# A change to a kernel

A Trainium2 kernel in raw Bass. Each change is traced through the code before it is run; then its result is given, and at the end why.

## The inputs

The reference program's inputs, by name, type and shape:

~~~text
x: float32 [2, 512, 128]
ctx_768: float32 [2, 154, 96]
g_xattn: float32 [1]
g_ffn: float32 [1]
L0_xattn_Wq: float32 [128, 128]
L0_xattn_bq: float32 [128]
L0_xattn_Wk: float32 [96, 128]
L0_xattn_bk: float32 [128]
L0_xattn_Wv: float32 [96, 128]
L0_xattn_bv: float32 [128]
L0_xattn_Wo: float32 [128, 128]
L0_xattn_bo: float32 [128]
L0_ffn_gate_w: float32 [128, 8]
L0_ffn_w1: float32 [8, 128, 512]
L0_ffn_b1: float32 [8, 512]
L0_ffn_w2: float32 [8, 512, 128]
L0_ffn_b2: float32 [8, 128]
~~~

## The kernel

This version passes the check below. Parts that the changes do not touch are left out, as marked.

~~~python
from contextlib import ExitStack
import concourse.bass as bass
from concourse import mybir
F32 = mybir.dt.float32
BF16 = mybir.dt.bfloat16
I32 = mybir.dt.int32
ALU = mybir.AluOpType
ACT = mybir.ActivationFunctionType
AX = mybir.AxisListType
P = 128
NB, NQ, C = 2, 512, 128
NK, CK = 154, 96
H, D = 16, 8
T = NB * NQ // P
TB = NQ // P
KL = NK - P
G, J = 4, 4
PR = H // 2
M = G // 2
RB = 3
E, FF = 8, 512
# ... lines 22 to 28 stand in the diff
DV = D + 1
# ... lines 30 to 36 stand in the diff
CLAMP = 1e4
LIMIT = 0.95 * CLAMP / SCALE
GD, GA, GP = 14, 4, 4
# ... lines 40 to 46 stand in the diff
m0.2 m0.3 m0.4 f0 q1 qc1 m0.5 m0.6 v0 m0.7 m0.8 qT1 m0.9 w0.3 m1.0 sh0
m1.1 m1.2 w0.3 s0.0 w0.2 s0.1 s0.2 s0.3 m1.3 x1 s0.4 s0.5 s0.6 s0.7 m1.4 q2
# ... lines 49 to 51 left out
s1.9 s1.10 s1.11 qT3 tu0.1 m2.7 s1.12 m2.8 s1.13 ph1.0 m2.9 s1.14 m3.0 s1.15 pv1.0 oc1.0
# ... lines 53 to 63 stand in the diff
    for word in ORDER.split():
        head, _, n = word.partition(".")
# ... lines 66 to 73 stand in the diff
    def __init__(self, place, before):
        self.place, self.before, self.turn, self.scores_before = place, before, None, None
def fillings(steps):
    last, count, open_, of = [0, 0], 0, None, {}
    held, scored = [0, 0], [None, None]
    def new(score):
        place = min((n for n in range(2) if open_ is None or n != open_[0].place), key=lambda n: held[n])
# ... lines 81 to 103 left out
def program(nc, a, out):
    ctx = ExitStack()
    with ctx:
        def sb(name, shape, dt=F32):
            return ctx.enter_context(nc.sbuf_tensor(name, shape, dt))
        def sem(name):
            return ctx.enter_context(nc.semaphore(name))
# ... lines 111 to 113 left out
        bias = sb("bias_rows", [P, 4, C])
# ... lines 115 to 119 left out
        w1 = sb("w1", [C, E, FF]); w2 = sb("w2", [P, E, FC, C])
        b1r = sb("b1_rows", [E * FC, P]); b2 = sb("b2", [P, E, C])
        zf = sb("zeros_f", [P, P]); zb = sb("zeros_b", [P, P], BF16)
# ... lines 123 to 133 stand in the diff
        cxT = sb("context_T", [CK1, NB * P])
# ... lines 135 to 146 left out
        rcs = sb("sum_reciprocals", [P, U * M * UT * 2 * J])
# ... lines 148 to 168 stand in the diff
        xg = qT[:].rearrange("p r q -> p (r q)").bitcast(F32)[:, 0:NBLK * ROW].rearrange("p (i c) -> p i c", i=NBLK)
        old = qs[:].rearrange("p t r c m -> p (t r c m)").bitcast(F32)
        w1c = old[:, 0:4 * FF].rearrange("p (s f) -> p s f", s=4)
        yo = old[:, 6 * FF:7 * FF].rearrange("p (s f) -> p s f", s=4)
        yb = old[:, 7 * FF:7 * FF + 2 * C].rearrange("p (s f) -> p s f", s=2)
        flat = pt[:].rearrange("p n c q -> p n (c q)")
# ... lines 175 to 181 left out
        gn = sb("numbers", [P, NB * H]); gnc = sb("numbers_count", [P, 1]); others = sb("others", [P, 1], I32)
        ring = [ctx.enter_context(nc.psum_tensor(f"ring{i}", [P, 512], F32)) for i in range(RB)]
        pa = [ctx.enter_context(nc.psum_tensor(f"wide{i}", [P, 1024], F32)) for i in range(2)]
        pv = ctx.enter_context(nc.psum_tensor("pv", [P, 512], F32))
        turned = [pv, ring[2]]
        x_in = [sem(f"x_in{i}") for i in range(NB)]; cx_in = sem("cx_in"); cxL_in = sem("cxL_in"); gates_in = sem("gates_in")
        wq_in = sem("wq_in"); wk_in = sem("wk_in"); wv_in = sem("wv_in"); weights_spread = sem("weights_spread"); weights_zero = sem("weights_zero"); wo_in = sem("wo_in")
        bq_in = sem("bq_in"); bk_in = sem("bk_in"); bo_in = sem("bo_in")
# ... lines 190 to 196 stand in the diff
        std_ready = sem("std_ready"); xl_ready = sem("xl_ready"); xl_scaled = sem("xl_scaled"); xbl_ready = sem("xbl_ready")
        cmean_ready = sem("cmean_ready")
# ... lines 199 to 203 left out
        ring_full = sem("ring_full"); ring_free = sem("ring_free")
        half_full = sem("half_full"); half_free = sem("half_free"); wide_full = sem("wide_full"); wide_free = sem("wide_free"); pv_full = sem("pv_full"); oT_ready = sem("oT_ready")
# ... lines 206 to 214 stand in the diff
        b1_ready = sem("b1_ready"); gathered = [sem(f"gathered{i}") for i in range(NBLK)]
        xgT_ps = sem("xgT_ps"); xgT_ready = sem("xgT_ready"); w1c_ready = sem("w1c_ready"); b1c_ready = sem("b1c_ready")
        h_ps = sem("h_ps"); hidden_ready = sem("hidden_ready")
        y_ps = sem("y_ps"); yb_ready = sem("yb_ready"); yo_ready = sem("yo_ready")
# ... lines 219 to 228 stand in the diff
            if s[0] == "score" and fills[s][0][1] == 3:
                exps[fills[s][0][0]] = len(exps)
        turn_of = {n: w.turn for w, n in exps.items()}
        at_ring = {s: n for n, s in enumerate(ringed)}
        freed = [sum(x[0] not in ("out", "kLT") for x in ringed[:n + 1]) for n in range(len(ringed))]
# ... lines 234 to 250 left out
        def _(sp):
# ... lines 252 to 270 left out
            for h in range(2):
                es = slice(h * E // 2, (h + 1) * E // 2)
# ... lines 273 to 289 stand in the diff
                sp.wait_ge(scattered[i % 4], 16 * (i // 4 + 1))
            for i in range(T):
                landed(i)
# ... lines 293 to 298 left out
        def _(act):
# ... lines 300 to 303 left out
            act.wait_ge(zeros, 1)
# ... lines 305 to 316 stand in the diff
                kind, u, n = s
# ... lines 318 to 417 left out
                elif kind == "fold1":
                    nc.scalar.activation(wo[:, C:], bank[:, 0:E], ACT.Copy).then_inc(folded, 1)
                    nc.scalar.activation(bog[:], bank[:, E:2 * E], ACT.Copy).then_inc(folded, 1)
                    nc.scalar.activation(xl[:, 0:TB, :].rearrange("p t e -> p (t e)"), bank[:, 2 * E:2 * E + TB * E], ACT.Copy
# ... lines 422 to 427 stand in the diff
                        act.wait_ge(ring_full, at_ring[("turn", (pvs - 2) // M, (pvs - 2) % M)] + 1)
                    nc.scalar.activation(oT[:, pvs % 2, :], pv[:, 0:UQ], ACT.Copy).then_inc(oT_ready, 1)
# ... lines 430 to 436 left out
            with act.If(act.value_load(odd[0:1, 0:1], min_val=0, max_val=P * P) > 0):
# ... lines 438 to 445 left out
                        nc.scalar.activation(gpT[0:KL, NQ:], pa[1][0:KL, NQ:], ACT.Copy).then_inc(gp_act, 1)
# ... lines 447 to 452 stand in the diff
            def copy_turned(i):
                act.wait_ge(xgT_ps, i + 1)
# ... lines 455 to 489 left out
        def _(pool):
# ... lines 491 to 588 left out
            nc.gpsimd.iota(ip_i[:], [[0, 1]], base=0, channel_multiplier=1).then_inc(iotas, 1)
            nc.gpsimd.memset(ones[:], 1.0).then_inc(iotas, 1)
# ... lines 591 to 617 stand in the diff
            pool.wait_ge(std_ready, 1)
            nc.gpsimd.tensor_tensor(xl[:, 0:TB, :], xl[:, 0:TB, :], std[:, 0:TB].unsqueeze(2).to_broadcast([P, TB, E]),
# ... lines 620 to 622 left out
            for u in range(U):
                ts = slice(UT * u, UT * u + UT)
                if u >= TB // UT:
# ... lines 626 to 671 stand in the diff
                    for i in range(a_, min(a_ + 2, NBLK)):
                        scatter(i)
        @block.vector
        def _(dve):
            chain = {"sem": dv, "count": 0}
            def link(ins):
                chain["count"] += 1
                ins.then_inc(chain["sem"], 1)
                dve.wait_ge(chain["sem"], chain["count"])
# ... lines 681 to 697 left out
            for b in range(NB):
                for part in range(2):
                    at = STK + H * part
                    o = ks[:, b * PR:(b + 1) * PR].rearrange("p r a m -> p (r a m)")[:, at:at + (P + 1) * (H - 1) + 1:P + 1]
                    nc.vector.memset(o, 1.0).then_inc(ks_ready[b], 1)
            nc.vector.memset(cxT[CK:CK1, :], 1.0).then_inc(ctx_ones, 1)
            dve.wait_ge(cleared_cx, 1)
# ... lines 705 to 758 stand in the diff
                    ex[i] = nc.vector.value_load(be[0:1, i:i + 1], min_val=0, max_val=E - 1)
            def weights(i):
                if i >= 4:
                    dve.wait_ge(h_ps, FC * (i - 3))
                src = w1[:].rearrange("d e f -> d (e f)")[:, bass.ds(ex[i] * FF, FF)]
# ... lines 764 to 767 left out
            def step(s):
                kind, u, n = s
                if kind == "first":
# ... lines 771 to 775 left out
                    weights(u)
# ... lines 777 to 793 stand in the diff
                    nc.vector.tensor_copy(qT[STK:P, 2:, uq], qT[STK:P, 0:1, uq].to_broadcast([P - STK, PR - 2, UQ])
# ... lines 795 to 898 left out
                elif kind == "out":
                    dve.wait_ge(ring_full, r + 1)
# ... lines 901 to 918 stand in the diff
                elif kind == "stat":
                    dve.wait_ge(x2_ready, U * n + u + 1)
                    for t in range(UT * u, UT * u + UT):
                        last = nc.vector.bn_stats(st2[:, t, :], x2[:, t, :])
                    link(last)
# ... lines 924 to 933 stand in the diff
            dve.wait_ge(ring_free, odd_known)
            is_odd = dve.value_load(odd[0:1, 0:1], min_val=0, max_val=P * P)
            with dve.If(is_odd > 0):
                chain["sem"], chain["count"], before = gp_link, 0, chain["count"]
# ... lines 938 to 974 left out
                with dve.If(dve.value_load(others[0:1, 0:1], min_val=0, max_val=P * NB * H * TB * NK) > 0):
                    for t in range(T):
                        nc.vector.tensor_copy(xn[:, t, :], ring[0][:, (t // TB) * C:(t // TB) * C + C]).then_inc(gp_out, 1)
# ... lines 978 to 984 stand in the diff
                for i in range(AT_ONCE):
                    load_expert(i)
# ... lines 987 to 993 stand in the diff
                dve.wait_ge(gathered[i], 16)
                if i >= 2:
                    dve.wait_ge(yo_ready, i - 1)
                if i < AT_ONCE:
                    dve.wait_ge(b2c_ready, AT_ONCE)
                    src = b2c[:, i, :]
# ... lines 1000 to 1013 stand in the diff
                weights(i + AT_ONCE)
# ... lines 1015 to 1017 left out
            used = blocks_used(dve)
# ... lines 1019 to 1049 left out
        def _(pe):
            def stay_warm(where, n):
                for _ in range(n):
                    nc.tensor.matmul(where[:, 0:512], zb[:], zb[:].unsqueeze(1).to_broadcast([P, 4, P]), start=True, stop=True)
# ... lines 1054 to 1065 stand in the diff
                    r = at_ring[s]
                    bank = ring[r % RB]
                    if r >= RB:
                        before = ringed[r - RB]
# ... lines 1070 to 1251 left out
                elif kind == "back":
                    if n == 0:
                        pe.wait_ge(ring_free, freed[at_ring[("turn", u, M - 1)]])
                    for t in range(UT):
# ... lines 1256 to 1261 stand in the diff
                elif kind == "out":
                    pe.wait_ge(ring_free, freed[at_ring[("back", u, n)]])
                    pe.wait_ge(wo_in, 16)
                    pe.wait_ge(folded, 2)
                    for t in range(UT):
# ... lines 1267 to 1301 stand in the diff
            is_odd = pe.value_load(odd[0:1, 0:1], min_val=0, max_val=P * P)
            with pe.If(is_odd > 0):
# ... lines 1304 to 1348 left out
                last.then_inc(gp_mean, 1)
# ... lines 1350 to 1369 stand in the diff
                if i >= 2:
# ... lines 1371 to 1441 left out
~~~

## The check

Each version is built for the chip and then run in the instruction-level simulator with its race detector on. The run must end, and the outputs must be finite and agree with the reference within bounds. A version can fail by a data race, a semaphore race, a deadlock, NaN or inf, wrong values, a read of memory that it has not written, or a refusal by the build. The simulator fills memory that was never written with NaN and refuses most reads of bytes that still belong to an earlier tile.

## Change 1, to the kernel above

~~~diff
--- before.py
+++ after.py
@@ -22,7 +22,9 @@
 FC = FF // P
 NBLK = T + E - 1
 CE = C + E
-ROW = 2 * C + E
+ROW = 2 + 2 * C
+ROOM = T * P
+NOWHERE = 2 * T * P
 NPT = 6
 STK = 96
 NC = 6
@@ -30,7 +32,6 @@
 CK1 = CK + 1
 U, UT = 4, 2
 UQ = UT * P
-AHEAD = 8
 AT_ONCE = 3
 CH = (J + 1) * G
 SCALE = float(D) ** -0.5
@@ -40,7 +41,7 @@
 EPS = 1e-5
 NAMES_OF = {"w": "warm", "c": "ctxT", "x": "xT", "k": "k", "l": "k2", "q": "q", "kT": "kT", "qT": "qT", "kL": "kLT", "v": "v",
             "f": "fold0", "lf": "left", "g": "fold1", "m": "max", "sh": "shift", "sp": "spread", "s": "score", "pv": "pv",
-            "tu": "turn", "ba": "back", "ou": "out", "st": "stat", "ro": "route", "no": "norm", "wt": "weight", "er": "early", "rk": "rank", "sl": "slots", "fi": "first", "pl": "places", "la": "lanes", "in": "inverse", "ta": "tally", "ch": "check",
+            "tu": "turn", "ba": "back", "ou": "out", "st": "stat", "ro": "route", "no": "norm", "nx": "normed", "wt": "weight", "er": "early", "fi": "first", "pl": "places", "ta": "tally", "ch": "check",
             "qc": "qcopy", "ph": "pvleft", "oc": "ocopy"}
 ORDER = """
 w0.11 c0 k0 l0 w1.2 x0 q0 qc0 kT0 lf0 w0.8 qT0 kL0 kT1 m0.0 m0.1
@@ -53,11 +54,11 @@
 m3.1 s1.16 sh2 s1.17 m3.2 sp2 s1.18 s1.19 tu1.0 s2.0 s2.1 s2.2 m3.3 s2.3 s2.4 m3.4
 ph1.1 s2.5 s2.6 s2.7 m3.5 s2.8 pv1.1 m3.6 ba0 oc1.1 s2.9 s2.10 s2.11 tu1.1 s2.12 m3.7
 s2.13 s2.14 m3.8 s2.15 ph2.0 m3.9 pv2.0 s2.16 s2.17 s2.18 ba1 sh3 oc2.0 s2.19 sp3 ou0
-s3.0 s3.1 st0 s3.2 s3.3 s3.4 s3.5 ph2.1 s3.6 pv2.1 oc2.1 s3.7 tu2.0 s3.8 s3.9 s3.10
-tu2.1 s3.11 s3.12 s3.13 s3.14 s3.15 ou1 ba2 s3.16 ph3.0 s3.17 pv3.0 s3.18 oc3.0 ro0 st1
-s3.19 ou2 st2 ro1 ph3.1 pv3.1 tu3.0 oc3.1 w1.2 tu3.1 no0 w1.3 ba3 er0 ta3 w1.1
-ou3 st3 ro2 wt0 no1 w1.6 rk0 sl0 wt1 pl0 la0 w2.6 in0 w2.2 ch3 w2.4
-fi0 fi1 fi2
+s3.0 s3.1 st0 s3.2 ou1 s3.3 st1 s3.4 s3.5 ro0 ph2.1 s3.6 pv2.1 oc2.1 s3.7 tu2.0
+s3.8 er0 s3.9 no0 s3.10 tu2.1 s3.11 s3.12 nx0 s3.13 s3.14 wt0 s3.15 ba2 s3.16 ph3.0
+s3.17 pv3.0 s3.18 oc3.0 s3.19 ou2 st2 ro1 ph3.1 pv3.1 tu3.0 oc3.1 w1.2 tu3.1 no1 w1.3
+ba3 er1 wt1 nx1 w1.1 ou3 st3 ro2 no2 w1.6 er2 nx2 wt2 pl0 ta3 w2.6
+w2.2 ch3 w2.4 fi0 fi1 fi2
 """
 def plan():
     steps = []
@@ -66,8 +67,6 @@
         steps.append((NAMES_OF[head[:-1]], int(head[-1]), int(n or 0)))
     return steps
 RT = ((0, TB), (TB, T - UT), (T - UT, T))
-TE = T - UT
-NT = ((0, TE), (TE, T))
 WIDE = ("ctxT", "xT", "v", "fold0", "fold1", "kT", "qT", "shift")
 RING = ("k", "k2", "q", "kLT", "max", "turn", "back", "check", "out")
 class Wide:
@@ -123,11 +122,11 @@
         idf = sb("ident_f", [P, P]); idb = sb("ident_b", [P, P], BF16)
         lmask = sb("left_mask", [P, J])
         mhalf = sb("minus_half", [P, T]); warm = sb("warm", [P, 2])
-        iota_i = sb("iota_i", [P, P], I32); io = sb("iota", [P, P]); iob = sb("iota_b", [P, P], BF16)
+        iota_i = sb("iota_i", [P, P], I32); io = sb("iota", [P, P])
         ip_i = sb("iota_p_i", [P, 1], I32); ip = sb("iota_p", [P, 1])
         one8 = sb("ones8", [P, E]); earlier = sb("earlier", [P, E])
         hi128 = sb("multiples_of_128", [P, NBLK + 1])
-        tri = sb("before", [P, P], BF16); ones = sb("ones", [P, P], BF16)
+        tri = sb("before", [P, P], BF16); ones = sb("ones", [P, P], BF16); share = sb("room_share", [P, E], BF16)
         st = sb("bn_stats", [P, T, 6]); mv = sb("mean_var", [P, T, 2])
         ve = sb("var_eps", [P, T]); rstd = sb("rstd", [P, T])
         xn = sb("x_normed", [P, T, C]); xnT = sb("x_normed_T", [P, T * P])
@@ -148,21 +147,20 @@
         fine = sb("fine", [P, T * H]); finec = sb("fine_count", [P, 1], BF16)
         odd = sb("odd", [P, 1], I32)
         tg = sb("tanh_gates", [P, 2]); xb = sb("x_plus_bias", [P, T, CE])
-        row = sb("row", [P, T, ROW])
-        xn2, x2, logits = row[:, :, 0:C], row[:, :, C:2 * C], row[:, :, 2 * C:2 * C + E]
-        rows = nc.dram_tensor("rows", (T * P, ROW), F32, kind="Internal").ap()
+        row = sb("row", [P, T, ROW + E])
+        xn2, x2, logits = row[:, :, 2:2 + C], row[:, :, 2 + C:ROW], row[:, :, ROW:]
+        rows = nc.dram_tensor("rows", (E * ROOM, ROW), F32, kind="Internal").ap()
         st2 = sb("bn_stats2", [P, T, 6]); mv2 = sb("mean_var2", [P, T, 2])
         rstd2 = sb("rstd2", [P, T])
-        lmax = sb("logit_max", [P, T]); nrstd2 = sb("minus_rstd2", [P, T]); lmin = sb("minus_scaled_max", [P, T]); le = sb("logit_exp", [P, T, E])
+        lmax = sb("logit_max", [P, T]); nrstd2 = sb("minus_rstd2", [P, T]); ld = sb("logit_below_max", [P, T, E]); le = sb("logit_exp", [P, T, E])
         ve2 = sb("var_eps2", [P, T]); ls = sb("exp_sum", [P, T]); lr = sb("exp_sum_recip", [P, T]); shift2 = sb("minus_mean_rstd", [P, T])
         eq = sb("is_max", [P, T, E]); em = sb("best", [P, T]); oh = sb("one_hot", [P, T, E], BF16)
         nbk = sb("blocks_gt", [P, E, T]); nb = sb("blocks", [P, E])
-        base = sb("first_block", [P, E]); end = sb("block_end", [P, E])
-        sl = sb("slot_of_expert", [P, T, E]); slot = sb("slot", [P, T])
-        ge = sb("block_ge", [P, T, NBLK + 1]); hs = sb("block_number", [P, T]); lo = sb("slot_in_block", [P, T])
-        olo = sb("slot_one_hot", [P, T, P], BF16); rhs = sb("block_one_hot", [P, T, 3, NBLK], BF16)
-        tokf = sb("slot_token", [P, NBLK]); gi = sb("gather_index", [P, NBLK], I32)
-        sif = sb("scatter_f", [P, NBLK]); si = sb("scatter_index", [P, NBLK], I32)
+        end = sb("block_end", [P, E]); lack = sb("blocks_lacking", [P, E])
+        sl = sb("slot_of_expert", [P, T, E]); slot = sb("slot", [P, T], I32)
+        si = sb("scatter_index", [P, NBLK], I32)
+        lacks = sb("block_lacks", [P, NBLK, E]); gap = sb("block_gap", [P, NBLK]); startf = sb("block_start_f", [P, NBLK])
+        start = sb("block_start", [P, NBLK], I32)
         bge = sb("block_past", [P, NBLK, E]); bef = sb("block_expert_f", [P, NBLK])
         be = sb("block_expert", [P, NBLK], I32); ub = sb("blocks_used", [P, 1], I32)
         b1 = sb("b1_T", [P, E * FC]); xgT = sb("gathered_T", [P, 2, P]); b1c = sb("b1_of_block", [P, 4, FC]); b2c = sb("b2_of_block", [P, AT_ONCE, C])
@@ -190,7 +188,7 @@
         gw_in = sem("gw_in"); w1_in = sem("w1_in"); w2_in = sem("w2_in"); b1_in = sem("b1_in"); b2_in = sem("b2_in")
         zeros = sem("zeros"); ident = sem("ident"); mask_step = sem("mask_step"); act_warm = sem("act_warm")
         ones_ready = sem("ones_ready"); iotas = sem("iotas"); consts2 = sem("consts2"); gates_ready = sem("gates_ready")
-        cleared_cx = sem("cleared_cx"); cleared_half = sem("cleared_half"); ctx_ones = sem("context_ones"); cleared_ksL = sem("cleared_ksL"); cleared_kLT = sem("cleared_kLT")
+        cleared_cx = sem("cleared_cx"); cleared_half = sem("cleared_half"); filled = sem("filled"); ctx_ones = sem("context_ones"); cleared_ksL = sem("cleared_ksL"); cleared_kLT = sem("cleared_kLT")
         cleared_ks = sem("cleared_ks"); cleared_qs = sem("cleared_qs"); cleared_v = sem("cleared_v")
         cleared_ms = sem("cleared_ms")
         gw_mean = sem("gw_mean"); gwc_ready = sem("gwc_ready"); folded = sem("folded"); bog_ready = sem("bog_ready")
@@ -206,9 +204,9 @@
         shift_ready = sem("shift_ready"); shift_begun = sem("shift_begun"); shift_spread = sem("shift_spread"); tally_ready = sem("tally_ready")
         xb_ready = sem("xb_ready"); x2_ready = sem("x2_ready")
         aggr2 = sem("aggr2"); rstd2_ready = sem("rstd2_ready"); shift2_ready = sem("shift2_ready"); xn2_ready = sem("xn2_ready")
-        lmax_ready = sem("lmax_ready"); nrstd2_ready = sem("nrstd2_ready"); le_ready = sem("le_ready"); weight_ready = sem("weight_ready"); rows_out = sem("rows_out")
-        oh_ready = sem("oh_ready"); rank_ps = sem("rank_ps"); rank_read = sem("rank_read"); olo_ready = sem("olo_ready"); lo_ready = sem("lo_ready"); inv_ps = sem("inv_ps")
-        index_ready = sem("index_ready"); weights_again = sem("weights_again"); b2c_ready = sem("b2c_ready"); expert_ready = sem("expert_ready")
+        ld_ready = sem("ld_ready"); nrstd2_ready = sem("nrstd2_ready"); le_ready = sem("le_ready"); weight_ready = sem("weight_ready"); xn2_last = sem("xn2_last"); placed = sem("placed")
+        oh_ready = sem("oh_ready"); rank_ps = sem("rank_ps"); rank_read = sem("rank_read"); slot_ready = sem("slot_ready"); start_ready = sem("start_ready"); si_ready = sem("si_ready")
+        weights_again = sem("weights_again"); b2c_ready = sem("b2c_ready"); expert_ready = sem("expert_ready")
         gp_dve = sem("general_dve"); gp_pe = sem("general_pe"); gp_act = sem("general_act")
         gp_link = sem("general_link"); gp_mean = sem("general_mean"); gp_out = sem("general_out")
         gp_left = sem("general_left"); gp_left_ready = sem("general_left_ready")
@@ -219,10 +217,9 @@
         scattered = [sem(f"scattered{i}") for i in range(4)]
         steps = plan()
         again = [(kind, u, 1) for u in range(U) for kind in ("back", "out", "stat")]
-        again += [("route", r, 1) for r in range(len(RT))]
-        again += [(kind, r, 1) for r in range(len(NT)) for kind in ("norm", "weight")]
-        again += [(kind, 0, 1) for kind in ("early", "rank", "slots", "places", "lanes", "inverse")]
-        ringed = [s for s in steps + again if s[0] in RING]
+        again += [(kind, r, 1) for r in range(len(RT)) for kind in ("route", "norm", "normed", "weight", "early")]
+        again += [("places", 0, 1)]
+        ringed = [s for s in steps + again if s[0] in RING or s[:2] == ("early", 0)]
         fills = fillings(steps)
         exps = {}
         for s in steps:
@@ -273,17 +270,33 @@
                 sp.dma_start(w1[:, es, :], w1v[:, es, :]).then_inc(w1_in, 16)
                 for e in range(h * E // 2, (h + 1) * E // 2):
                     sp.dma_start(w2[:, e], w2v[:, e]).then_inc(w2_in, 16)
-            rv = rows.rearrange("(t p) c -> p t c", p=P)
-            def rows_of(n):
-                for r, (lo_, hi_) in enumerate(NT):
-                    sp.wait_ge(weight_ready, len(NT) * n + r + 1)
-                    sp.wait_ge(xn2_ready, T * n + hi_)
-                    sp.dma_start(rv[:, lo_:hi_, :], row[:, lo_:hi_, :]).then_inc(rows_out, 16)
-            rows_of(0)
+            flat_rows = rows.rearrange("(p n) c -> p (n c)", p=P).rearrange("p (m z) -> p m z", z=P)
+            parts = E * ROOM * ROW // P // P
+            def fill():
+                for n in range(E):
+                    m = slice(parts * n // E, parts * (n + 1) // E)
+                    sp.dma_start(flat_rows[:, m, :], zf[:].unsqueeze(1).to_broadcast([P, m.stop - m.start, P])).then_inc(filled, 16)
+            def load_blocks(n):
+                sp.wait_ge(start_ready, n + 1)
+                at = {}
+                def address(i):
+                    at[i] = sp.value_load(start[0:1, i:i + 1], min_val=0, max_val=E * ROOM - P)
+                for i in range(4):
+                    address(i)
+                sp.wait_ge(placed, 16 * T * (n + 1))
+                for i in range(NBLK):
+                    sp.dma_start(xg[:, i, :], rows[bass.ds(at[i], P), :]).then_inc(gathered[i], 16)
+                    if i + 4 < NBLK:
+                        address(i + 4)
+            sp.wait_ge(zeros, 1)
+            fill()
+            load_blocks(0)
             sp.wait_ge(ring_free, odd_known)
             with sp.If(sp.value_load(odd[0:1, 0:1], min_val=0, max_val=P * P) > 0):
-                sp.wait_ge(rows_out, 16 * len(NT))
-                rows_of(1)
+                for i in range(NBLK):
+                    sp.wait_ge(gathered[i], 16)
+                fill()
+                load_blocks(1)
                 sp.wait_ge(expert_ready, 4)
             used = blocks_used(sp)
             def landed(i):
@@ -305,12 +318,17 @@
             nc.scalar.activation(warm[:, 0:1], zf[:, 0:1], ACT.Exp).then_inc(act_warm, 1)
             pvs = 0
             def exponentials(s):
-                lo_, hi_ = NT[s[1]]
-                act.wait_ge(shift2_ready, 2 * (len(NT) * s[2] + s[1] + 1))
+                lo_, hi_ = RT[s[1]]
+                act.wait_ge(ld_ready, len(RT) * s[2] + s[1] + 1)
+                act.wait_ge(rstd2_ready, len(RT) * s[2] + s[1] + 1)
                 for t in range(lo_, hi_):
-                    nc.scalar.activation(le[:, t, :], logits[:, t, :], ACT.Exp, bias=lmin[:, t:t + 1], scale=rstd2[:, t:t + 1],
+                    nc.scalar.activation(le[:, t, :], ld[:, t, :], ACT.Exp, scale=rstd2[:, t:t + 1],
                                          accum_out=ls[:, t:t + 1]).then_inc(le_ready, 1)
-                for t in range(lo_, hi_):
+            def normed(s):
+                if s[1] == len(RT) - 1:
+                    return
+                act.wait_ge(shift2_ready, (len(RT) - 1) * s[2] + s[1] + 1)
+                for t in range(*RT[s[1]]):
                     nc.scalar.activation(xn2[:, t, :], x2[:, t, :], ACT.Identity, bias=shift2[:, t:t + 1],
                                          scale=rstd2[:, t:t + 1]).then_inc(xn2_ready, 1)
             for s in steps:
@@ -422,6 +440,8 @@
                                          ).then_inc(wide_free, 1)
                 elif kind == "norm":
                     exponentials(s)
+                elif kind == "normed":
+                    normed(s)
                 elif kind == "ocopy":
                     act.wait_ge(pv_full, pvs + 1)
                     if pvs >= 2:
@@ -447,6 +467,8 @@
                 for s in again:
                     if s[0] == "norm":
                         exponentials(s)
+                    elif s[0] == "normed":
+                        normed(s)
                 act.wait_ge(expert_ready, 4)
                 act.wait_ge(act_warm, 2)
                 nc.scalar.activation(warm[:, 1:2], warm[:, 0:1], ACT.Gelu).then_inc(act_warm, 1)
@@ -591,27 +613,37 @@
             nc.gpsimd.memset(one8[:], 1.0).then_inc(iotas, 1)
             pool.wait_ge(iotas, 4)
             nc.gpsimd.tensor_copy(io[:], iota_i[:]).then_inc(consts2, 1)
-            nc.gpsimd.tensor_copy(iob[:], iota_i[:]).then_inc(consts2, 1)
-            nc.gpsimd.memset(base[:, 0:1], 0.0).then_inc(consts2, 1)
             nc.gpsimd.tensor_copy(ip[:], ip_i[:]).then_inc(consts2, 1)
             nc.gpsimd.affine_select(out=tri[:], in_=ones[:], compare_op=ALU.is_gt, fill=0.0, base=0,
                                     pattern=[[1, P]], channel_multiplier=-1).then_inc(consts2, 1)
-            pool.wait_ge(consts2, 5)
+            pool.wait_ge(consts2, 3)
             nc.gpsimd.tensor_scalar(earlier[:], io[:, 0:E], -0.5 / E, 0.5, ALU.mult, ALU.add).then_inc(consts2, 1)
             nc.gpsimd.tensor_scalar(hi128[:], io[:, 0:NBLK + 1], float(P), None, ALU.mult).then_inc(consts2, 1)
+            nc.gpsimd.tensor_scalar(share[:], io[:, 0:E], float(ROOM // P), None, ALU.mult).then_inc(consts2, 1)
+            pool.wait_ge(consts2, 6)
+            nc.gpsimd.tensor_scalar(row[:, :, 1], hi128[:, 0:T], ip[:], -float(NOWHERE), ALU.add, ALU.add).then_inc(consts2, 1)
             def inverse_std2(r, n):
-                ts = slice(*NT[r])
-                at = len(NT) * n + r
-                pool.wait_ge(aggr2, T * n + NT[r][1])
+                ts = slice(*RT[r])
+                at = len(RT) * n + r
+                pool.wait_ge(aggr2, T * n + RT[r][1])
                 nc.gpsimd.tensor_scalar(ve2[:, ts], mv2[:, ts, 1], EPS, None, ALU.add).then_inc(pl, 1)
                 pool.wait_ge(pl, at + 1)
                 nc.gpsimd.tensor_tensor(rstd2[:, ts], ve2[:, ts], mhalf[:, ts], ALU.pow).then_inc(rstd2_ready, 1)
-                pool.wait_ge(lmax_ready, len(RT) * n + 2 + r)
-                pool.wait_ge(rstd2_ready, at + 1)
-                nc.gpsimd.tensor_scalar(nrstd2[:, ts], rstd2[:, ts], -1.0, None, ALU.mult).then_inc(nrstd2_ready, 1)
-                pool.wait_ge(nrstd2_ready, at + 1)
-                nc.gpsimd.tensor_tensor(lmin[:, ts], lmax[:, ts], nrstd2[:, ts], ALU.mult).then_inc(shift2_ready, 1)
-                nc.gpsimd.tensor_tensor(shift2[:, ts], mv2[:, ts, 0], nrstd2[:, ts], ALU.mult).then_inc(shift2_ready, 1)
+                if r < len(RT) - 1:
+                    pool.wait_ge(rstd2_ready, at + 1)
+                    nc.gpsimd.tensor_scalar(nrstd2[:, ts], rstd2[:, ts], -1.0, None, ALU.mult).then_inc(nrstd2_ready, 1)
+                    pool.wait_ge(nrstd2_ready, (len(RT) - 1) * n + r + 1)
+                    nc.gpsimd.tensor_tensor(shift2[:, ts], mv2[:, ts, 0], nrstd2[:, ts], ALU.mult).then_inc(shift2_ready, 1)
+            def place(t, n):
+                r = next(r for r, (lo_, hi_) in enumerate(RT) if t < hi_)
+                pool.wait_ge(slot_ready, len(RT) * n + r + 1)
+                pool.wait_ge(weight_ready, len(RT) * n + r + 1)
+                if r < len(RT) - 1:
+                    pool.wait_ge(xn2_ready, RT[-1][0] * n + t + 1)
+                else:
+                    pool.wait_ge(xn2_last, UT * n + t - RT[r][0] + 1)
+                nc.gpsimd.indirect_dma_start(rows[:], bass.IndirectOffsetOnAxis(ap=slot[:, t:t + 1], axis=0), row[:, t, 0:ROW],
+                                             None).then_inc(placed, 16)
             pool.wait_ge(wide_free, fills[("fold1", 0, 0)][0].turn)
             pool.wait_ge(gates_ready, 1)
             nc.gpsimd.tensor_scalar(bog[:], bog[:], tg[:, 0:1], None, ALU.mult).then_inc(bog_ready, 1)
@@ -626,46 +658,34 @@
                     pool.wait_ge(xl_ready, u - TB // UT + 1)
                 nc.gpsimd.tensor_tensor(xb[:, ts, C:], xl[:, ts, :], bog[:].unsqueeze(1).to_broadcast([P, UT, E]),
                                         ALU.add).then_inc(xbl_ready, 1)
-            def early_lanes(n, tiles):
-                pool.wait_ge(lo_ready, n + 1)
-                for t in tiles:
-                    nc.gpsimd.tensor_scalar(olo[:, t, :], iob[:], lo[:, t:t + 1], None, ALU.is_equal).then_inc(olo_ready, 1)
+            pool.wait_ge(consts2, 7)
+            pool.wait_ge(filled, 16 * E)
             inverse_std2(0, 0)
-            early_lanes(0, range(TE // 2))
+            for t in range(*RT[0]):
+                place(t, 0)
             inverse_std2(1, 0)
-            early_lanes(0, range(TE // 2, TE))
+            place(RT[1][0], 0)
+            inverse_std2(2, 0)
+            for t in range(RT[1][0] + 1, T):
+                place(t, 0)
             ov = out.rearrange("b q c -> (b q) c")
-            def gather(i):
-                nc.gpsimd.indirect_dma_start(xg[:, i, :], None, rows[:], bass.IndirectOffsetOnAxis(ap=gi[:, i:i + 1], axis=0)
-                                             ).then_inc(gathered[i], 16)
             def scatter(i):
+                pool.wait_ge(si_ready, i + 1)
                 pool.wait_ge(yo_ready, i + 1)
                 nc.gpsimd.indirect_dma_start(ov, bass.IndirectOffsetOnAxis(ap=si[:, i:i + 1], axis=0),
                                              yo[:, i % 4, :], None, bounds_check=T * P - 1,
                                              oob_is_err=False).then_inc(scattered[i % 4], 16)
-            pool.wait_ge(rows_out, 16 * len(NT))
-            pool.wait_ge(index_ready, 1)
-            for i in range(AHEAD):
-                gather(i)
             pool.wait_ge(ring_free, odd_known)
             with pool.If(pool.value_load(odd[0:1, 0:1], min_val=0, max_val=P * P) > 0):
-                inverse_std2(0, 1)
-                inverse_std2(1, 1)
-                early_lanes(1, range(TE))
-                pool.wait_ge(rows_out, 2 * 16 * len(NT))
-                pool.wait_ge(index_ready, 4)
+                pool.wait_ge(filled, 2 * 16 * E)
+                for r in range(len(RT)):
+                    inverse_std2(r, 1)
+                    for t in range(*RT[r]):
+                        place(t, 1)
                 pool.wait_ge(expert_ready, 4)
-                for i in range(AHEAD):
-                    pool.wait_ge(gathered[i], 16)
-                    gather(i)
             used = blocks_used(pool)
-            pool.wait_ge(index_ready, 2)
             for i in range(T):
                 scatter(i)
-                if AHEAD + 2 * i < NBLK:
-                    with pool.If(used > AHEAD + 2 * i):
-                        for j in range(AHEAD + 2 * i, min(AHEAD + 2 * i + 2, NBLK)):
-                            gather(j)
             with ExitStack() as nest:
                 for a_ in range(T, NBLK, 2):
                     nest.enter_context(pool.If(used > a_))
@@ -705,54 +725,37 @@
             nc.vector.memset(cxL[CK:CK1, :, :, 0:KL], 1.0).then_inc(ctx_ones, 1)
             statistics(0)
             normalise()
-            def early(n):
-                dve.wait_ge(rank_ps, 2 * n + 1)
-                got = pv[:, 0:TE * E].rearrange("p (t e) -> p t e", e=E)
-                nc.vector.tensor_tensor(sl[:, 0:TE, :], got, oh[:, 0:TE, :], ALU.mult).then_inc(rank_read, 1)
-                dve.wait_ge(rank_read, n + 1)
-                link(nc.vector.tensor_reduce(slot[:, 0:TE], sl[:, 0:TE, :], AX.X, ALU.add))
-                link(nc.vector.tensor_tensor(ge[:, 0:TE, 0:TE], slot[:, 0:TE].unsqueeze(2).to_broadcast([P, TE, TE]),
-                                             hi128[:, 1:TE + 1].unsqueeze(1).to_broadcast([P, TE, TE]), ALU.is_ge))
-                link(nc.vector.tensor_reduce(hs[:, 0:TE], ge[:, 0:TE, 0:TE], AX.X, ALU.add))
-                nc.vector.scalar_tensor_tensor(lo[:, 0:TE], hs[:, 0:TE], -float(P), slot[:, 0:TE], ALU.mult, ALU.add
-                                               ).then_inc(lo_ready, 1)
-            def blocks_of(n):
+            def early(s):
+                r, n = s[1:]
+                lo_, hi_ = RT[r]
+                if r == 0:
+                    dve.wait_ge(ring_full, at_ring[s] + 1)
+                    got, read = ring[at_ring[s] % RB][:, 0:TB * E], ring_free
+                else:
+                    dve.wait_ge(rank_ps, 2 * n + r)
+                    got, read = pv[:, (lo_ - TB) * E:(hi_ - TB) * E], rank_read
+                nc.vector.tensor_tensor(sl[:, lo_:hi_, :], got.rearrange("p (t e) -> p t e", e=E), oh[:, lo_:hi_, :], ALU.mult
+                                        ).then_inc(read, 1)
+                dve.wait_ge(read, freed[at_ring[s]] if r == 0 else 2 * n + r)
+                with nc.allow_low_precision("whole numbers under 8192"):
+                    nc.vector.tensor_reduce(slot[:, lo_:hi_], sl[:, lo_:hi_, :], AX.X, ALU.add).then_inc(slot_ready, 1)
+            def places_of(n):
                 dve.wait_ge(rank_ps, 2 * n + 2)
-                cnt = pv[:, T * E:T * E + E]
+                cnt = pv[:, TB * E:TB * E + E]
                 link(nc.vector.tensor_tensor(nbk[:], cnt.unsqueeze(2).to_broadcast([P, E, T]),
                                              hi128[:, 0:T].unsqueeze(1).to_broadcast([P, E, T]), ALU.is_gt))
                 link(nc.vector.tensor_reduce(nb[:], nbk[:], AX.X, ALU.add))
-                link(nc.vector.tensor_tensor_scan(base[:, 1:E], one8[:, 1:E], nb[:, 0:E - 1], 0.0, ALU.mult, ALU.add))
-            def slots_of(n):
-                link(nc.vector.scalar_tensor_tensor(sl[:], base[:].unsqueeze(1).to_broadcast([P, T, E]), float(P),
-                                                    pv[:, 0:T * E].rearrange("p (t e) -> p t e", e=E), ALU.mult, ALU.add))
-                link(nc.vector.tensor_tensor(sl[:], sl[:], oh[:], ALU.mult))
-                link(nc.vector.tensor_reduce(slot[:], sl[:], AX.X, ALU.add))
-            def places_of(n):
-                link(nc.vector.tensor_tensor(ge[:], slot[:].unsqueeze(2).to_broadcast([P, T, NBLK + 1]),
-                                        hi128[:].unsqueeze(1).to_broadcast([P, T, NBLK + 1]), ALU.is_ge))
-                link(nc.vector.tensor_reduce(hs[:, TE:], ge[:, TE:, 1:], AX.X, ALU.add))
-                link(nc.vector.scalar_tensor_tensor(lo[:, TE:], hs[:, TE:], -float(P), slot[:, TE:], ALU.mult, ALU.add))
-            def lanes_of(n):
-                for t in range(TE, T):
-                    nc.vector.tensor_scalar(olo[:, t, :], iob[:], lo[:, t:t + 1], None, ALU.is_equal).then_inc(olo_ready, 1)
-                link(nc.vector.tensor_tensor(rhs[:, :, 0, :], ge[:, :, 0:NBLK], ge[:, :, 1:NBLK + 1], ALU.subtract))
-                nc.vector.tensor_scalar(rhs[:, :, 1, :], rhs[:, :, 0, :], ip[:], None, ALU.mult).then_inc(olo_ready, 1)
-                nc.vector.tensor_tensor(rhs[:, :, 2, :], rhs[:, :, 0, :], hi128[:, 0:T].unsqueeze(2).to_broadcast([P, T, NBLK]),
-                                        ALU.mult).then_inc(olo_ready, 1)
-                link(nc.vector.tensor_tensor(end[:], base[:], nb[:], ALU.add))
+                link(nc.vector.tensor_tensor_scan(end[:], one8[:], nb[:], 0.0, ALU.mult, ALU.add))
+                nc.vector.tensor_copy(ub[:], end[:, E - 1:E]).then_inc(expert_ready, 1)
+                link(nc.vector.tensor_scalar(lack[:], nb[:], -1.0, float(ROOM // P), ALU.mult, ALU.add))
                 link(nc.vector.tensor_tensor(bge[:], io[:, 0:NBLK].unsqueeze(2).to_broadcast([P, NBLK, E]),
                                              end[:].unsqueeze(1).to_broadcast([P, NBLK, E]), ALU.is_ge))
+                link(nc.vector.tensor_tensor(lacks[:], bge[:], lack[:].unsqueeze(1).to_broadcast([P, NBLK, E]), ALU.mult))
+                link(nc.vector.tensor_reduce(gap[:], lacks[:], AX.X, ALU.add))
+                link(nc.vector.scalar_tensor_tensor(startf[:], gap[:], float(P), hi128[:, 0:NBLK], ALU.mult, ALU.add))
+                nc.vector.tensor_scalar(start[:], startf[:], float(E * ROOM - P), None, ALU.min).then_inc(start_ready, 1)
                 link(nc.vector.tensor_reduce(bef[:], bge[:], AX.X, ALU.add))
                 nc.vector.tensor_scalar(be[:], bef[:], float(E - 1), None, ALU.min).then_inc(expert_ready, 1)
-                nc.vector.tensor_copy(ub[:], end[:, E - 1:E]).then_inc(expert_ready, 1)
-            def indices_of(n):
-                dve.wait_ge(inv_ps, n + 1)
-                inv = ring[1][:, 0:3 * NBLK].rearrange("p (a i) -> p a i", a=3)
-                link(nc.vector.tensor_reduce(tokf[:], inv[:, 1:3].rearrange("p a i -> p i a"), AX.X, ALU.add))
-                nc.vector.tensor_copy(gi[:], tokf[:]).then_inc(index_ready, 1)
-                link(nc.vector.scalar_tensor_tensor(sif[:], inv[:, 0], -float(2 * T * P), tokf[:], ALU.mult, ALU.add))
-                nc.vector.tensor_scalar(si[:], sif[:], float(2 * T * P), None, ALU.add).then_inc(index_ready, 1)
             ex = {}
             def load_expert(i):
                 if i < NBLK:
@@ -777,17 +780,14 @@
                     nc.vector.tensor_copy(b2c[:, u, :], b2[:].rearrange("p e c -> p (e c)")[:, bass.ds(ex[u] * C, C)]
                                           ).then_inc(b2c_ready, 1)
                 if kind == "early":
-                    early(n)
-                if kind == "rank":
-                    blocks_of(n)
-                if kind == "slots":
-                    slots_of(n)
+                    early(s)
                 if kind == "places":
                     places_of(n)
-                if kind == "lanes":
-                    lanes_of(n)
-                if kind == "inverse":
-                    indices_of(n)
+                if kind == "normed" and u == len(RT) - 1:
+                    dve.wait_ge(rstd2_ready, len(RT) * n + u + 1)
+                    for t in range(*RT[u]):
+                        nc.vector.tensor_scalar(xn2[:, t, :], x2[:, t, :], mv2[:, t, 0:1], rstd2[:, t:t + 1],
+                                                ALU.subtract, ALU.mult).then_inc(xn2_last, 1)
                 if kind == "spread":
                     uq = slice(UQ * u, UQ * u + UQ)
                     dve.wait_ge(wide_free, fills[("shift", u, 0)][0].turn)
@@ -901,18 +901,19 @@
                     dve.wait_ge(xb_ready, 3)
                     dve.wait_ge(xbl_ready, u + 1)
                     ts = slice(UT * u, UT * u + UT)
-                    nc.vector.scalar_tensor_tensor(row[:, ts, C:], bank[:, 0:UT * CE].rearrange("p (t c) -> p t c", c=CE),
+                    nc.vector.scalar_tensor_tensor(row[:, ts, 2 + C:], bank[:, 0:UT * CE].rearrange("p (t c) -> p t c", c=CE),
                                                    tg[:, 0:1], xb[:, ts, :], ALU.mult, ALU.add).then_inc(x2_ready, 1)
                 elif kind == "route":
                     ts = slice(*RT[u])
                     shape = [P, RT[u][1] - RT[u][0], E]
                     dve.wait_ge(consts2, 7)
                     dve.wait_ge(x2_ready, U * n + RT[u][1] // UT)
-                    nc.vector.tensor_reduce(lmax[:, ts], logits[:, ts, :], AX.X, ALU.max).then_inc(lmax_ready, 1)
-                    dve.wait_ge(lmax_ready, len(RT) * n + u + 1)
-                    link(nc.vector.tensor_tensor(eq[:, ts, :], logits[:, ts, :], lmax[:, ts].unsqueeze(2).to_broadcast(shape),
-                                                 ALU.is_equal))
-                    link(nc.vector.tensor_tensor(eq[:, ts, :], eq[:, ts, :], earlier[:].unsqueeze(1).to_broadcast(shape), ALU.add))
+                    link(nc.vector.tensor_reduce(lmax[:, ts], logits[:, ts, :], AX.X, ALU.max))
+                    nc.vector.tensor_tensor(ld[:, ts, :], logits[:, ts, :], lmax[:, ts].unsqueeze(2).to_broadcast(shape),
+                                            ALU.subtract).then_inc(ld_ready, 1)
+                    dve.wait_ge(ld_ready, len(RT) * n + u + 1)
+                    link(nc.vector.scalar_tensor_tensor(eq[:, ts, :], ld[:, ts, :], 0.0, earlier[:].unsqueeze(1).to_broadcast(shape),
+                                                        ALU.is_ge, ALU.add))
                     link(nc.vector.tensor_reduce(em[:, ts], eq[:, ts, :], AX.X, ALU.max))
                     nc.vector.tensor_tensor(oh[:, ts, :], eq[:, ts, :], em[:, ts].unsqueeze(2).to_broadcast(shape),
                                             ALU.is_equal).then_inc(oh_ready, 1)
@@ -924,10 +925,10 @@
                     for t in range(UT * u, UT * u + UT):
                         nc.vector.bn_aggr(mv2[:, t, :], st2[:, t, :]).then_inc(aggr2, 1)
                 elif kind == "weight":
-                    ts = slice(*NT[u])
-                    dve.wait_ge(le_ready, T * n + NT[u][1])
+                    ts = slice(*RT[u])
+                    dve.wait_ge(le_ready, T * n + RT[u][1])
                     link(nc.vector.reciprocal(lr[:, ts], ls[:, ts]))
-                    nc.vector.tensor_scalar(row[:, ts, 2 * C], lr[:, ts], tg[:, 1:2], None, ALU.mult).then_inc(weight_ready, 1)
+                    nc.vector.tensor_scalar(row[:, ts, 0], lr[:, ts], tg[:, 1:2], None, ALU.mult).then_inc(weight_ready, 1)
             for s in steps:
                 step(s)
             dve.wait_ge(bk_in, 16)
@@ -978,7 +979,7 @@
                     dve.wait_ge(gp_out, T)
                 nc.vector.tensor_copy(gm[:, 0:1], gnc[:]).then_inc(gp_link, 1)
                 chain["count"] += 1
-                for i in range(AHEAD):
+                for i in range(NBLK):
                     dve.wait_ge(gathered[i], 16)
                 for s in again:
                     step(s)
@@ -987,7 +988,7 @@
                     link(nc.vector.tensor_copy(b2c[:, i, :], b2[:].rearrange("p e c -> p (e c)")[:, bass.ds(ex[i] * C, C)]))
                     link(nc.vector.tensor_copy(w1c[:, i, :], w1[:].rearrange("d e f -> d (e f)")[:, bass.ds(ex[i] * FF, FF)]))
                     nc.vector.tensor_copy(b1c[:, i, :], b1[:, bass.ds(ex[i] * FC, FC)]).then_inc(weights_again, 1)
-                for i in range(AHEAD):
+                for i in range(NBLK):
                     dve.wait_ge(gathered[i], 32)
                 chain["sem"], chain["count"] = dv, before
             def weighted_bias(i):
@@ -1000,14 +1001,15 @@
                 else:
                     src = b2[:].rearrange("p e c -> p (e c)")[:, bass.ds(ex[i] * C, C)]
                 g = xg[:, i, :]
-                nc.vector.scalar_tensor_tensor(yb[:, i % 2, :], src, g[:, 2 * C:2 * C + 1], g[:, C:2 * C], ALU.mult, ALU.add
+                nc.vector.scalar_tensor_tensor(yb[:, i % 2, :], src, g[:, 0:1], g[:, 2 + C:ROW], ALU.mult, ALU.add
                                                ).then_inc(yb_ready, 1)
+                nc.vector.tensor_scalar(si[:, i:i + 1], g[:, 1:2], float(NOWHERE), None, ALU.add).then_inc(si_ready, 1)
             def finish(i):
                 dve.wait_ge(yb_ready, i + 1)
                 dve.wait_ge(y_ps, i + 1)
                 if i >= 4:
                     dve.wait_ge(scattered[i % 4], 16 * (i // 4))
-                nc.vector.scalar_tensor_tensor(yo[:, i % 4, :], ring[i % 2][:, 0:C], xg[:, i, 2 * C:2 * C + 1], yb[:, i % 2, :],
+                nc.vector.scalar_tensor_tensor(yo[:, i % 4, :], ring[i % 2][:, 0:C], xg[:, i, 0:1], yb[:, i % 2, :],
                                                ALU.mult, ALU.add).then_inc(yo_ready, 1)
             for i in range(T - AT_ONCE):
                 load_expert(i + AT_ONCE)
@@ -1054,12 +1056,8 @@
             pvs = [0]
             def step(s):
                 kind, u, n = s
-                if kind == "early":
-                    early(n)
-                if kind == "rank":
-                    rank(n)
-                if kind == "inverse":
-                    inverse(n)
+                if kind == "early" and u:
+                    ranks(u, n)
                 b = u * UT // TB
                 uq = slice(UQ * u, UQ * u + UQ)
                 if s in at_ring:
@@ -1256,6 +1254,8 @@
                         src = xn[:, UT * u + t, :] if n else ot[:, u % 2, t, :]
                         last = nc.tensor.transpose(bank[:, t * P:(t + 1) * P], src, idf[:])
                     last.then_inc(ring_full, 1)
+                elif kind == "early" and u == 0:
+                    first_ranks(bank, n)
                 elif kind == "check":
                     pe.wait_ge(tally_ready, 1)
                     nc.tensor.matmul(bank[:, 0:1], ones[:], finec[:], start=True, stop=True).then_inc(ring_full, 1)
@@ -1267,35 +1267,37 @@
                         last = nc.tensor.matmul(bank[:, t * CE:(t + 1) * CE], onT[:, u % 2, t * P:(t + 1) * P], wo[:],
                                                 start=True, stop=True)
                     last.then_inc(ring_full, 1)
-            def early(n):
+            def within(o, lo_, hi_, width, stop):
+                nc.tensor.matmul(o[:, 0:(hi_ - lo_) * E], tri[:], oh[:, lo_:hi_, :].rearrange("p t e -> p (t e)"),
+                                 start=(lo_ == 0), stop=False, skip_group_check=True)
+                for t in range(lo_, hi_):
+                    n = width - (t - lo_) - 1
+                    if n:
+                        nc.tensor.matmul(o[:, (width - n) * E:width * E], ones[:], oh[:, t:t + 1, :].to_broadcast([P, n, E]),
+                                         start=False, stop=False, skip_group_check=True)
+                return nc.tensor.matmul(o[:, 0:(hi_ - lo_) * E], ones[:], share[:].unsqueeze(1).to_broadcast([P, hi_ - lo_, E]),
+                                        start=False, stop=stop, skip_group_check=True)
+            def ahead_of(o, tiles, width):
+                for t in range(tiles):
+                    nc.tensor.matmul(o[:, 0:width * E], ones[:], oh[:, t:t + 1, :].to_broadcast([P, width, E]),
+                                     start=(t == 0), stop=False, skip_group_check=True)
+            def first_ranks(bank, n):
+                pe.wait_ge(consts2, 7)
+                pe.wait_ge(oh_ready, len(RT) * n + 1)
+                within(bank, 0, TB, TB, True).then_inc(ring_full, 1)
+            def ranks(r, n):
+                lo_, hi_ = RT[r]
+                o = pv[:, (lo_ - TB) * E:]
                 pe.wait_ge(oT_ready, U * M)
                 pe.wait_ge(consts2, 7)
-                pe.wait_ge(oh_ready, len(RT) * n + 2)
-                flat = oh[:].rearrange("p t e -> p (t e)")
-                nc.tensor.matmul(pv[:, 0:TE * E], tri[:], flat[:, 0:TE * E], start=True, stop=False, skip_group_check=True)
-                for d in range(1, TE):
-                    last = nc.tensor.matmul(pv[:, d * E:TE * E], ones[:], flat[:, 0:(TE - d) * E], start=False, stop=True,
-                                            skip_group_check=True)
-                last.then_inc(rank_ps, 1)
-            def rank(n):
-                flat = oh[:].rearrange("p t e -> p (t e)")
-                pe.wait_ge(rank_read, n + 1)
-                for t in range(TE):
-                    nc.tensor.matmul(pv[:, TE * E:(T + 1) * E], ones[:], oh[:, t:t + 1, :].to_broadcast([P, T + 1 - TE, E]),
-                                     start=False, stop=False, skip_group_check=True)
-                pe.wait_ge(oh_ready, len(RT) * (n + 1))
-                nc.tensor.matmul(pv[:, TE * E:T * E], tri[:], flat[:, TE * E:], start=False, stop=False, skip_group_check=True)
-                for t in range(TE, T):
-                    last = nc.tensor.matmul(pv[:, (t + 1) * E:(T + 1) * E], ones[:],
-                                            oh[:, t:t + 1, :].to_broadcast([P, T - t, E]), start=False, stop=(t == T - 1),
-                                            skip_group_check=True)
-                last.then_inc(rank_ps, 1)
-            def inverse(n):
-                pe.wait_ge(olo_ready, (T + 2) * (n + 1))
-                for t in range(T):
-                    last = nc.tensor.matmul(ring[1][:, 0:3 * NBLK], olo[:, t, :], rhs[:, t].rearrange("p a i -> p (a i)"),
-                                            start=(t == 0), stop=(t == T - 1))
-                last.then_inc(inv_ps, 1)
+                width = hi_ - lo_
+                if r == 2:
+                    pe.wait_ge(rank_read, 2 * n + 1)
+                    width += 1
+                pe.wait_ge(oh_ready, len(RT) * n + r)
+                ahead_of(o, lo_, width)
+                pe.wait_ge(oh_ready, len(RT) * n + r + 1)
+                within(o, lo_, hi_, width, True).then_inc(rank_ps, 1)
             for s in steps:
                 step(s)
             pe.wait_ge(ring_free, odd_known)
@@ -1350,20 +1352,18 @@
                 pe.wait_ge(gp_link, 4)
                 for s in again:
                     step(s)
-                pe.wait_ge(index_ready, 4)
                 pe.wait_ge(expert_ready, 4)
                 pe.wait_ge(weights_again, AT_ONCE)
-                for i in range(AHEAD):
+                for i in range(NBLK):
                     pe.wait_ge(gathered[i], 32)
             stay_warm(pa[0], 7)
-            pe.wait_ge(index_ready, 1)
             pe.wait_ge(w2_in, 16 * E)
             pe.wait_ge(expert_ready, 2)
             def turn_rows(i):
                 pe.wait_ge(gathered[i], 16)
                 if i >= 2:
                     pe.wait_ge(xgT_ready, i - 1)
-                nc.tensor.transpose(turned[i % 2][:, 0:P], xg[:, i, 0:C], idf[:]).then_inc(xgT_ps, 1)
+                nc.tensor.transpose(turned[i % 2][:, 0:P], xg[:, i, 2:2 + C], idf[:]).then_inc(xgT_ps, 1)
             def first_half(i):
                 pe.wait_ge(xgT_ready, i + 1)
                 pe.wait_ge(w1c_ready, i + 1)
~~~

### Trace

**Step 1. Hunks in order.**
- Constants: `ROW` becomes 2+256 = 258, `ROOM` 1024, `NOWHERE` 2048; `AHEAD`, `TE`, `NT` go.
- `ORDER`: `nx` is new, `er` is per route part; rank, slots, lanes and inverse go.
- Buffers: `share`, `ld`, `lack`, `lacks`, `gap`, `startf`, `start` come; `slot` becomes I32; `iob`, `ge`, `olo`, `rhs`, `gi` and others go. `rows` is now [8192, 258] in DRAM.
- Semaphores: six go, seven come.
- `("early", 0)` enters the ring list.
- SP: `fill`, `load_blocks`. ACT: `exponentials`, `normed`. Pool: constants, `inverse_std2`, `place`, `scatter`. DVE: `early`, `places_of`, last `normed`, `route`, `weight`, `si`. PE: `first_ranks`, `ranks`, transposes at columns 2 to 129.

**Step 2. Layout of `row`.** Is any column unwritten or overlapped? The width is 266. Column 0 is the weight, 1 the token, 2:130 is `xn2`, 130:258 is `x2`, 258:266 the logits. `out` writes `row[:, ts, 2 + C:]`, 136 = `CE` columns. Column 1 comes from Pool: `hi128[:, 0:T] + ip - 2048`, token minus 2048. All 258 shipped columns have a writer.

**Step 3. `consts2`.** Pool increments for `io`, `ip`, `tri` (3), then waits 3; `earlier`, `hi128`, `share` make 6; it waits 6, then column 1 makes 7. `share`, `hi128` and `ip` have landed before they are used. Consumers still wait 7, and Pool waits 7 before `place`.

**Step 4. Fill.** Does it cover `rows`? 8192·258/128 = 16512 floats per partition, `parts` = 129. Cuts: n=0 gives 0..16, n=4 gives 64..80, n=7 gives 112..129, all covered. Reading `zf` follows `zeros` ≥ 1, the wait ACT makes before reading it. The source repeats, which the Trainium skill's DMA page permits; destinations are distinct. Eight DMAs share `filled`, but Pool waits for 128, the complete sum, so no partial count can pass.

**Step 5. Ranks, r=0.** `within(bank, 0, 4, 4, True)`: `tri` starts columns 0:32; t=0 adds to 8:32, t=1 to 16:32, t=2 to 24:32, t=3 none. `ones` by `share` adds 128·8e = 1024e, the expert's room; 8e ≤ 56 is exact in bf16.

**Step 6. Ranks, r=1 and 2.** r=1: four earlier tiles over columns 0:16, start at t=0, then its own. r=2: `o` starts at column 16, width 3, six earlier tiles, `tri` on two, t=6 adds to two slots, t=7 to the count slot. Counts land at 32:40 = `TB*E`, without `share`. Does the second start damage r=1? The Trainium skill's PSUM page says it clears bits across the bank, not data. PE waits `rank_read` ≥ 2n+1, so r=1 is closed and already read, and there is no PE/DVE bank collision either.

**Step 7. Ring entry for early 0.** The late ring order is `ba1 ou0 ou1 tu2.0 er0 tu2.1 ba2 ou2`. `er0` reuses the bank of `ou0`. `freed` counts `early` since only `out` and `kLT` are excluded, and DVE increments `ring_free` once. `ou2` takes that bank next. Unseen evacuation lines 795 to 898 decide which engine frees the others; the printed waits (`out` on its back, `back` on its turns) chain them.

**Step 8. Does the moved `no0` deadlock?** ACT waits `rstd2_ready` 1, from Pool after `aggr2` 4, from `st0` and `st1`, earlier in the order. Pool first waits `filled`, which asks nothing of these steps. Pool `place(0..3)` waits `slot_ready` 1 (`er0`), `weight_ready` 1 (`wt0`), `xn2_ready` t+1 (`nx0`). `place(4)` needs `er1`, `wt1`, `nx1`, which need only `inverse_std2(1)`, issued before it. Then `inverse_std2(2)` feeds `no2` and `nx2`, and `place(5)` to `place(7)` follow. No cycle. Pool's `xl_ready` producer is in unseen lines, yet sits ahead of the same Pool point.

**Step 9. Counts over two passes.** `shift2_ready` is 2 per pass (r=0,1), `xn2_ready` 6, `xn2_last` 2, `le_ready` 8, `rstd2_ready` 3; waits for n=1 begin at 3, 7, 1+2, 12 and 4. They match.

**Step 10. Same-engine reads on DVE.** `slot`'s reduce reads `sl` after waiting on `read`. `eq` reads `ld` after `ld_ready`. Last `normed` reads `mv2` and `rstd2` after `rstd2_ready`, which Pool raised after `aggr2` 8; both pointer scalars are fp32. `places_of` links each intermediate. The int32 reduce is inside `allow_low_precision`; the values are below 8192.

**Step 11. Block starts.** For i in expert e, `gap` is the sum of 8−nb over experts that ended, so start is 128·(8e + local block). An unused block gives at least 8192, clamped to 8064, and 8064+128 = 8192 stays inside `rows`. Its contents are filled or placed, therefore finite. 1024 tokens need at least 8 blocks, so the unconditional scatters 0..7 are all used.

**Step 12. Loads and overlay.** `xg` needs 15·258·4 = 15480 bytes, less than the former 15840 over `qT`. `start_ready` follows `rank_ps` 2, which follows PE's `oT_ready` wait, hence all scores. Loads wait `placed` ≥ 128, the full sum of eight scatters. Slots are unique, so no destination repeats. `value_load` of address i+4 stays ahead of its DMA.

**Step 13. Expert phase.** `turn_rows(0)` overwrites `pv` after `gathered[0]`, which follows `start_ready`, after the count was read. `si` is written by DVE, and Pool waits `si_ready` i+1. Padding gives 0+2048, above `bounds_check` 1023, and is skipped. `expert_ready` now counts `ub` before `be`; the printed PE wait of 2 covers both, while the wait in "first" is among unseen lines 771 to 775.

**Step 14. General path.** SP waits every `gathered[i]` before refilling; Pool waits `filled` 256; DVE waits all 15 before rewriting `row` and `slot`; `placed` 256 gates the reload. Whether the unseen general code touches the upper part of `qT`, now loaded earlier, cannot be read here.

**Step 15. Weighing.** Space falls (`olo`, `rhs`, `iob` exceed the additions), and semaphores grow by one. No printed line yields a fault. The riskiest access is the SP read of `rows` behind fill and indirect scatters, closed by `sp.wait_ge(placed, 16 * T * (n + 1))` together with Pool's `filled` wait. The remaining doubt is the reordered `expert_ready` and the unseen general path. The forecast is a pass.

Verdict before the run: it passes the check (chance of passing: 75 in 100).

### Result

The version failed with a semaphore race.

~~~text
SemaphoreRace: The program ends on core 0 but no engine of the core is ordered after these semaphore increments. Wait for each on core 0 before the program ends (a plain Pool drain also waits for Pool's own DMAs):
  semaphore $221 gathered12: SP (I-288) (incremented it to 16)
  semaphore $222 gathered13: SP (I-293) (incremented it to 16)
  semaphore $223 gathered14: SP (I-298) (incremented it to 16)
~~~

## Trying a fix

The message names `gathered12`, `gathered13` and `gathered14`: SP raised each to 16, and nothing is ordered after that before the program ends. `load_blocks(0)` issues all NBLK = 8 + 8 - 1 = 15 loads, whatever the routing. Waits on the last blocks stand only in the expert phase, likely under tests of `used`, and in the general branch on `odd`. The three names fit a run with at most 12 blocks used and that branch skipped. Before the change, Pool gathered blocks from 8 upward only under `used`; the change made the increments unconditional and left the waits conditional. A repair can supply an unconditional wait for every load. The end of `load_blocks` serves both passes, with 16 * (n + 1), and makes the wait loop before the second `fill()` redundant. The other new semaphores have unconditional waits, or waits under the same condition as their increments.

~~~diff
--- before.py
+++ after.py
@@ -289,4 +289,6 @@
                     if i + 4 < NBLK:
                         address(i + 4)
+                for i in range(NBLK):
+                    sp.wait_ge(gathered[i], 16 * (n + 1))
             sp.wait_ge(zeros, 1)
             fill()
@@ -294,6 +296,4 @@
             sp.wait_ge(ring_free, odd_known)
             with sp.If(sp.value_load(odd[0:1, 0:1], min_val=0, max_val=P * P) > 0):
-                for i in range(NBLK):
-                    sp.wait_ge(gathered[i], 16)
                 fill()
                 load_blocks(1)
~~~

SP now waits for all 15 loads in each pass, so it is ordered after every increment on either path. The second increments come after SP's wait for 16, so that wait cannot race. The loads depend only on `start_ready` and `placed`, which need nothing that SP issues later, so no cycle appears. No buffer or semaphore is added. What remains is a fault elsewhere that this message hid, likely in the left-out general path; a pass is likely. Chance of passing: 88 in 100.

The patched version passed the check.

The run confirms that SP's wait for all 15 loads ends the message and breaks nothing the check exercises; the patched version was not run on a chip. The patch cures the fault. SP now reaches the test of `odd` only after the loads have landed; a wait after that branch would leave this free. The run does not show whether the branch was taken. The pairing of blocks under `used` was a reading of left-out lines.

## Why change 1 failed

The rule comes from the message: before the program ends, some engine must be ordered after every DMA's semaphore increment, whether or not the data is used. In the passing kernel the later gathers stood under `pool.If(used > AHEAD + 2 * i)`, so issue matched use.

For a chip the matter is unclear (not run): the unused rows feed no output.

The trace in hindsight. Step 11 came closest. It noted that an unused block is still loaded from a clamped address, said "Its contents are filled or placed, therefore finite", and stopped at the data. Step 12 likewise checked what gates the loads but not who awaits their completion; "Loads wait `placed` ≥ 128" concerns only their start. No step asked whether a load that nobody needs still needs a wait.

Step 11 also established that blocks 0 to 7 are always used, which leaves only 8 to 14 in doubt. Step 14 listed waits on all 15, but those stand inside the branch for odd numbers, so an ordinary run skips them. Step 15's "No printed line yields a fault" falls with this.

Steps 10 and 14 also missed a read that no message reports and that the patched version leaves as it was. In the branch for odd numbers, `load_expert(i)` reads `be` right after `places_of` writes it as its last instruction, with no wait printed between them. A `dve.wait_ge(expert_ready, 4)` before that loop would order it. The recounted sizes, cuts, rank columns and semaphore totals hold.

To carry over. When a change makes conditional DMAs unconditional or moves them to another engine's queue, list for each semaphore, on every path on which it is incremented, a wait that comes before the program ends (for Pool's own DMAs a plain Pool drain also serves), including for transfers whose data nobody uses.
